# A change to a kernel

A Trainium2 kernel in raw Bass. Each change is traced through the code before it is run; then its result is given, and at the end why.

## The inputs

From the reference program:

~~~python
kernel_name = 'mk_flamingo_gated_d1_seqx_r4_4e5f4d'
~~~

The reference program's inputs, by name, type and shape:

~~~text
x: float32 [8, 256, 512]
ctx_2048: float32 [8, 256, 512]
mask_BxS2_bk0: bool [8, 256]
g_xattn: float32 [1]
g_ffn: float32 [1]
L0_ffn_w_router: float32 [8, 512]
L0_ffn_w_gate: float32 [8, 192, 512]
L0_ffn_w_up: float32 [8, 192, 512]
L0_ffn_w_down: float32 [8, 512, 192]
~~~

## The kernel

This version passes the check below. Parts that the changes do not touch are left out, as marked.

~~~python
import concourse.bass as bass
from concourse import mybir
from concourse.alu_op_type import AluOpType as ALU
from contextlib import ExitStack, nullcontext
B, S, D = 8, 256, 512
T = B * S
E, I = 8, 192
NTK = 16
NT = 39
NTP = 40
NF = 2 * T // 128
KC = 4
DW = 520
NB = 5
# ... lines 15 to 32 stand in the diff
    AX = mybir.AxisListType
    x2s = nc.dram_tensor("x2s", [ROWS, DW], fp32, kind="Internal").ap()
    ctx = ExitStack()
    with ctx:
        def sb(name, shape, dt=fp32, where=None):
            return (where or ctx).enter_context(nc.sbuf_tensor(name, shape, dt))
        def pb(name):
            return ctx.enter_context(nc.psum_tensor(name, [128, 512], fp32))
        def sem(name):
            return ctx.enter_context(nc.semaphore(name))
        WGh = sb("WGh", [128, E, KC, 2 * I], f32r)
        WGl = sb("WGl", [128, E, KC, 2 * I], f32r)
        WD1h = sb("WD1h", [128, E, D], f32r)
        WD1l = sb("WD1l", [128, E, D], f32r)
        WD2 = sb("WD2", [128, E, D], f32r)
        WGhf = WGh[:].rearrange("p e k c -> p (e k c)")
        WGlf = WGl[:].rearrange("p e k c -> p (e k c)")
        CS = sb("CS", [128, 525])
        ident = CS[:, 0:128]
        io128 = CS[:, 128:256]
# ... lines 53 to 60 left out
        io40 = CS[:, 342:382]
# ... lines 62 to 65 left out
        tri = CB[:, 0:128]
        onesb = CB[:, 128:256]
# ... lines 68 to 73 stand in the diff
        nb2 = sb("nb2", [128, 16])
        mv1 = sb("mv1", [128, 16, 2])
        mv2 = sb("mv2", [128, 16, 2])
        st = sb("st", [128, 2, 6])
        nmx = sb("nmx", [128, 16])
        rsum = sb("rsum", [128, 16])
        rinv = sb("rinv", [128, 16])
        GB = sb("GB", [128, 10])
# ... lines 82 to 85 left out
        IXI = sb("IXI", [128, NTP], i32)
        ER = sb("ER", [1, NTP], i32)
# ... lines 88 to 95 stand in the diff
        CX = sb("CX", [128, 2, 2, DW], where=a)
        XL = sb("XL", [128, D], where=a)
        XLT = sb("XLT", [128, 2, KC, 128], where=a)
        P = sb("P", [128, 2, S], where=a)
        PT = sb("PT", [128, 2, 2, 128], where=a)
# ... lines 101 to 109 stand in the diff
        mb = sb("mb", [128, S + E], bf16, where=a)
        gr = sb("gr", [B, 2], where=a)
        gt = sb("gt", [B, 2], where=a)
        va = sb("va", [B, 1], where=a)
        gv = sb("gv", [B, 10], where=a)
# ... lines 115 to 124 left out
        Qi = sb("Qi", [128, 2, 2], i32, where=a)
        rr = sb("rr", [128, 2, 2], where=a)
        nti = sb("nti", [128, E], i32, where=a)
        ntf = sb("ntf", [128, E], where=a)
# ... lines 129 to 136 left out
        zz = P[:, 0, 0:NTP]
# ... lines 138 to 140 left out
        XG = sb("XG", [128, NX, DW], where=b_)
# ... lines 142 to 150 left out
        YT = sb("YT", [128, NB, D], where=b_)
# ... lines 152 to 155 left out
        PC, PTB = pb("PC"), pb("PTB")
        SC = [S0, S1]
        HV = DW // 2
        V0 = 512 - HV
        CW = PC[:, 16:32]
# ... lines 161 to 165 left out
        s_x = [sem(f"s_xb{i}") for i in range(NXT)]
        s_ct = [sem(f"s_ct{i}") for i in range(2)]
        s_cx = [sem(f"s_cx{i}") for i in range(2)]
        s_ws = [sem(f"s_ws{i}") for i in range(NST)]
# ... lines 170 to 177 left out
        s_st1 = sem("s_st1")
# ... lines 179 to 184 left out
        s_sc = sem("s_sc")
        s_mx = sem("s_mx")
# ... lines 187 to 189 left out
        s_pv = sem("s_pv")
        s_x2 = sem("s_x2")
# ... lines 192 to 197 stand in the diff
        s_wrc = sem("s_wrc")
        s_cwp = sem("s_cwp")
        s_cw = sem("s_cw")
# ... lines 201 to 208 left out
        s_cb = sem("s_cb")
        s_oh = sem("s_oh")
# ... lines 211 to 216 stand in the diff
        s_cnt = sem("s_cnt")
        s_tsb = sem("s_tsb")
# ... lines 219 to 238 left out
        s_cj = sem("s_cj")
        s_y = sem("s_y")
# ... lines 241 to 247 stand in the diff
                c = slice(1536 * e + 512 * n, 1536 * e + 512 * n + 512)
                return wgu[3 * e + n], WGlf[:, c].bitcast(fp32), WGhf[:, c], WGlf[:, c]
            if n == 4:
# ... lines 251 to 261 stand in the diff
        def _(sp):
            def loadx(k):
                if k >= NXT:
                    sp.wait_ge(s_so[(k - NXT) % 4], 16 * ((k - NXT) // 4 + 1))
                    sp.wait_ge(s_y2, k - NXT + 1)
                sp.dma_start(X[:, k % NXT, :], x[k // 2][:, k % 2, :]).then_inc(s_x[k % NXT], 16)
            def loadct(b):
                if b >= 2:
                    sp.wait_ge(s_sc, 2 * (b - 1))
                sp.dma_start(CT[:, b % 2, :, 0:S], ctxt[b]).then_inc(s_ct[b % 2], 16)
            def loadcx(b):
                if b >= 2:
                    sp.wait_ge(s_pv, 2 * (b - 1))
                sp.dma_start(CX[:, b % 2, :, 0:D], ctxn[b]).then_inc(s_cx[b % 2], 16)
# ... lines 276 to 283 stand in the diff
            sp.dma_start(mrow[:], mask).then_inc(s_m, 16)
            sp.dma_start(gr[:, :], gates).then_inc(s_m, 16)
            sp.dma_start(CB[:, :], cstb).then_inc(s_cb2, 16)
            sp.dma_start(WR[:, :, :], wr).then_inc(s_cb2, 16)
# ... lines 288 to 294 left out
            for u in units(1):
                loadw(u)
            for k in range(4, NXT):
                loadx(k)
            sp.wait_ge(s_z, 1)
            for i in range(NB):
                r = slice(T + 128 * i, T + 128 * i + 128)
                sp.dma_start(x2s[r, :], Z).then_inc(s_zd, 16)
                sp.dma_start(out[r, :], Z[:, 0:D]).then_inc(s_zd, 16)
            for s in range(STEPS + 2):
                if s % 2 == 1 and 2 <= (s + 1) // 2 < B:
                    loadct((s + 1) // 2)
                if s % 2 == 0 and 2 <= s // 2 < B:
                    loadcx(s // 2)
                if NXT <= s + 3 < NTK:
# ... lines 310 to 318 stand in the diff
                    sp.dma_start(rows(x2s, k)[:, 0:D], Y2[:, k % 2, :]).then_inc(s_sy[k % 2], 16)
                k = s - 3
# ... lines 321 to 331 stand in the diff
            pool.wait_ge(s_c, 16)
            last = [None]
# ... lines 334 to 336 left out
            def rstd(mv, k, rs, s_in, s_out):
                last[0] = (s_out, k + 1)
                pool.wait_ge(s_in, k + 1)
                pool.tensor_tensor(out=rs[:, k:k + 1], in0=mv[:, k, 1:2], in1=mhalf, op=ALU.pow).then_inc(s_out, 1)
            def lo(u):
                pool.wait_ge(s_wh, u + 1)
                _, raw, hi, low = wunit(u)
                half = part(u)[1] == 4
                p = slice(64, 128) if half else slice(0, 128)
                if half:
                    settle()
                pool.tensor_tensor(out=low, in0=raw[p], in1=hi[p].bitcast(fp32), op=ALU.subtract).then_inc(s_wl, 1)
                last[0] = (s_wl, u + 1)
                if half:
                    settle()
# ... lines 352 to 364 stand in the diff
            pool.wait_ge(s_zd, 32 * NB)
            pool.wait_ge(s_sy[0], 16 * 8)
# ... lines 367 to 381 left out
            def fence(j):
                with pool.If((turns[(j - 1) // 13] & (1 << (j - 1) % 13)) != 0):
# ... lines 384 to 387 left out
            turns = [pool.value_load(TN[0:1, g:g + 1], min_val=0, max_val=(1 << 13) - 1) for g in range(3)]
            live = tiles_of(pool)
            for j in range(NT):
                with lives(pool, live, j):
# ... lines 392 to 394 left out
                    pool.indirect_dma_start(out=out, out_offset=bass.IndirectOffsetOnAxis(ap=IXI[:, j:j + 1], axis=0),
                                            in_=YT[:, j % NB, :], in_offset=None, compute_op=ALU.add)\
# ... lines 397 to 404 stand in the diff
                    pool.wait_ge(s_add[j % NB], 16 * (j // NB + 1))
            for j in range(NT - NX, NT):
                with lives(pool, live, j - NX):
                    pool.wait_ge(s_g[j % NX], 16 * (j // NX + 1))
        @block.scalar
        def _(act):
            act.wait_ge(s_m, 32)
            act.activation(gt[:, :], gr[:, :], ACT.Tanh).then_inc(s_gt, 1)
            def ev1(k):
# ... lines 414 to 416 left out
                act.activation(XLT[:, k % 2, :, :], A0[:, :].rearrange("p (k c) -> p k c", k=KC), ACT.Copy)\
                    .then_inc(s_xt, 1)
            def exp(k):
# ... lines 420 to 426 stand in the diff
                if k >= 2:
                    act.wait_ge(s_pv, k - 1)
                act.activation(PT[:, k % 2, :, :], A1[:, 0:256].rearrange("p (k c) -> p k c", k=2),
                               ACT.Copy).then_inc(s_pt, 1)
            def xln(k):
# ... lines 432 to 434 left out
                act.activation(XL[:, :], X[:, k % NXT, :], ACT.Identity, bias=nb1[:, k:k + 1],
                               scale=rs1[:, k:k + 1]).then_inc(s_xl, 1)
            def x2ln(k):
                act.wait_ge(s_nb2, k + 1)
                if k == 0:
                    act.wait_ge(s_zd, 32 * NB)
                if k >= 2:
# ... lines 442 to 447 stand in the diff
            xln(0)
            for s in range(STEPS):
                if s < NTK:
# ... lines 451 to 460 stand in the diff
                    act.activation(e2[:, :, :], dd[:, :, :], ACT.Exp).then_inc(s_e2, 1)
                if 0 <= s - 3 < NTK:
                    x2ln(s - 3)
                if 0 <= s - 1 < NTK:
                    exp(s - 1)
                for u in units(s):
                    hi(u)
# ... lines 468 to 470 left out
            act.activation(EJ[:, :, :], PL[:, 0:NTP * E].rearrange("p (j e) -> p j e", e=E), ACT.Copy,
                           scale=GB[:, 8:9])\
                .then_inc(s_ej, 1)
            def xhi(j):
# ... lines 475 to 477 left out
                act.activation(XTh[:, j % 2, :, :], (A0, A1)[j % 2][:, :].rearrange("p (k c) -> p k c", k=KC),
                               ACT.Copy).then_inc(s_xh, 1)
            def silu(j):
# ... lines 481 to 483 left out
                act.activation(SG[:, j % 2, :], SC[j % 2][:, 0:I], ACT.Silu).then_inc(s_sg, 1)
            def hhi(j):
# ... lines 486 to 488 left out
                act.activation(HTh[:, j % 2, :, :], (PC, PTB)[j % 2][:, 0:256].rearrange("p (k c) -> p k c", k=2),
                               ACT.Copy).then_inc(s_hh, 1)
            def yev(j):
                act.wait_ge(s_dn, j + 1)
                act.wait_ge(s_cj, j + 1)
                if j >= NB:
                    act.wait_ge(s_add[j % NB], 16 * (j // NB))
# ... lines 496 to 514 stand in the diff
        @block.vector
        def _(dve):
            chain = [0]
            def link(ins):
                chain[0] += 1
                ins.then_inc(s_d, 1)
                dve.wait_ge(s_d, chain[0])
# ... lines 522 to 524 left out
            link(dve.memset(gv[:, :], 0.0))
            def mark(ins):
                chain[0] += 1
                ins.then_inc(s_d, 1)
# ... lines 529 to 546 stand in the diff
                    .then_inc(s_out, 1)
# ... lines 548 to 560 stand in the diff
                if k == 0:
                    dve.wait_ge(s_gb, 1)
                    dve.tensor_copy(GB[:, :], A1[:, 0:10]).then_inc(s_gbc, 1)
# ... lines 564 to 569 stand in the diff
                done[k] = n
                yield
            def x2(k):
                need(done[k])
                dve.wait_ge(s_pv, k + 1)
                xt = X[:, k % NXT, :]
                dve.wait_ge(s_xw, k + 1)
                dve.scalar_tensor_tensor(out=LG[:, k, :], in0=PV[:, V0 + D:V0 + DW], scalar=rinv[:, k:k + 1],
                                         in1=XW[:, k, :], op0=ALU.mult, op1=ALU.add).then_inc(s_lg, 1)
                dve.scalar_tensor_tensor(out=xt, in0=PV[:, V0:V0 + D], scalar=rinv[:, k:k + 1], in1=xt,
# ... lines 580 to 586 stand in the diff
                    n = mark(dve.max(out=mx[:, i, :], in_=LG[:, 2 * b + i, :]))
                    yield
                need(n)
                for i in range(2):
                    last = dve.max_index(out=ix[:, i, :], in_max=mx[:, i, :], in_values=LG[:, 2 * b + i, :])
                    if i == 0:
                        yield
                last.then_inc(s_lc, 1)
                yield
            def gap(b):
                if b:
                    dve.wait_ge(s_e2, b)
                n = mark(dve.tensor_tensor(dd[:, :, :], mx[:, :, 1:2], mx[:, :, 0:1], ALU.subtract))
                yield
                need(n)
                dve.wait_ge(s_rs2, 2 * b + 2)
                dve.tensor_tensor(dd[:, :, :], dd[:, :, :], rs2[:, 2 * b:2 * b + 2].unsqueeze(2), ALU.mult)\
                    .then_inc(s_dd, 1)
                yield
            def ranks(b):
                dve.wait_ge(s_lc, b + 1)
                n = mark(dve.tensor_tensor(OH[:, :, :, :], io8,
                                           ix[:, :, 0:2].unsqueeze(3).to_broadcast([128, 2, 2, E]), ALU.is_equal))
                yield
                need(n)
                dve.tensor_tensor(MS[:, b, :, :], OH[:, :, 0, :], OH[:, :, 1, :], ALU.add).then_inc(s_ms, 1)
                yield
                if b >= RB:
                    return
                dve.wait_ge(s_ms, b + 1)
                dve.wait_ge(s_rn, b + 1)
                n = mark(dve.tensor_tensor(Rt[:, :], Rn[:, b, :], MS[:, b, 0, :], ALU.add))
                yield
                need(n)
                dve.tensor_tensor(Rn[:, b + 1, :], Rt[:, :], MS[:, b, 1, :], ALU.add).then_inc(s_rn, 1)
                yield
            def slots(b):
                dve.wait_ge(s_cum, b + 1)
                dve.tensor_tensor(pr[:, :, :, :], OH[:, :, :, :],
                                  PC[:, 0:16].rearrange("p (i e) -> p i e", i=2).unsqueeze(2)
                                  .to_broadcast([128, 2, 2, E]), ALU.mult).then_inc(s_cr, 1)
                yield
                dve.wait_ge(s_cr, b + 1)
                n = mark(dve.reduce_sum(sl[:, :, :], pr[:, :, :, :], AX.X))
                yield
                need(n)
                n = mark(dve.tensor_scalar(Qi[:, :, :], sl[:, :, :], 1.0 / 128, -0.49609375, ALU.mult, ALU.add))
                yield
                need(n)
                n = mark(dve.scalar_tensor_tensor(out=rr[:, :, :], in0=Qi[:, :, :], scalar=-128.0, in1=sl[:, :, :],
                                                  op0=ALU.mult, op1=ALU.add))
# ... lines 638 to 651 stand in the diff
                dve.wait_ge(s_e2, b + 1)
                n = mark(dve.tensor_scalar(den[:, :, :], e2[:, :, :], 1.0, None, ALU.add))
                yield
                need(n)
                n = mark(dve.reciprocal(cc[:, :, 0:1], den[:, :, :]))
                yield
                need(n)
                n = mark(dve.tensor_tensor(cc[:, :, 1:2], cc[:, :, 0:1], e2[:, :, :], ALU.mult))
                yield
                need(n)
                n = mark(dve.tensor_tensor(pc[:, :, :, :], OH[:, :, :, :],
                                           cc[:, :, :].unsqueeze(3).to_broadcast([128, 2, 2, E]), ALU.mult))
                yield
                need(n)
                dve.tensor_tensor(comb[:, 2 * b:2 * b + 2, :], pc[:, :, 0, :], pc[:, :, 1, :], ALU.add)\
                    .then_inc(s_cb, 1)
                yield
            def tiles():
                dve.wait_ge(s_cnt, 1)
                n = mark(dve.tensor_scalar(nti[:, :], CN, 1.0 / 128, 0.49609375, ALU.mult, ALU.add))
                yield
                need(n)
                n = mark(dve.tensor_copy(ntf[:, :], nti[:, :]))
                yield
                need(n)
                n = mark(dve.tensor_tensor(pn[:, :, :], lte, ntf[:, :].unsqueeze(1).to_broadcast([128, 2, E]),
                                           ALU.mult))
                yield
                need(n)
                n = mark(dve.reduce_sum(sv[:, :], pn[:, :, :], AX.X))
                yield
                need(n)
                n = mark(dve.tensor_scalar(bad[:, :], sv[:, 1:2], lq, 1000.0, ALU.is_le, ALU.mult))
                yield
                need(n)
                n = mark(dve.scalar_tensor_tensor(out=jq[:, :], in0=sv[:, 0:1], scalar=lq, in1=bad[:, :],
                                                  op0=ALU.add, op1=ALU.add))
                yield
                need(n)
                dve.tensor_scalar(sel[:, :], io40, jq[:, 0:1], None, ALU.is_equal).then_inc(s_sel, 1)
                yield
            def braid(p, q):
                for _ in p:
                    next(q, None)
                    yield
                yield from q
            def queue(*parts):
                for p in parts:
                    yield from p
            side = []
            def weave(main, every):
                def step():
                    while side:
                        if next(side[0], side) is not side:
                            return
                        side.pop(0)
                wait = 0
                for _ in main:
                    for _ in range(wait):
                        step()
                    wait = 2 if every else 1
                while every > 1 and side:
                    step()
# ... lines 715 to 720 stand in the diff
                pass
            link(dve.tensor_reduce(va[:, :], mrow[:, :], AX.X, ALU.max))
            dve.tensor_scalar(mb[0:B, 0:S], mbf, va[:, 0:1], None, ALU.mult).then_inc(s_mb, 1)
            dve.wait_ge(s_gt, 1)
            link(dve.tensor_scalar(gv[:, 0:8], ident[0:B, 0:B], va[:, 0:1], gt[:, 0:1], ALU.mult, ALU.mult))
            dve.tensor_scalar(gv[:, 8:9], ident[0:B, 0:1], gt[:, 1:2], None, ALU.mult).then_inc(s_gv, 1)
            dve.wait_ge(s_wm, 1)
            for i in range(2):
                dve.scalar_tensor_tensor(out=CT[:, i, :, S:S + E], in0=WM.unsqueeze(1).to_broadcast([128, KC, E]),
                                         scalar=-1.0 / D, in1=WR[:, :, :], op0=ALU.mult, op1=ALU.add)\
# ... lines 731 to 741 stand in the diff
                    main.append(x2(s - 3))
                if s + 2 < NTK:
                    main.append(st1(s + 2))
                if 0 <= s - 3 < NTK:
                    main.append(nbias(mv2, rs2, nb2, s - 3, s_rs2, s_nb2))
                if 0 <= s - 1 < NTK:
# ... lines 748 to 770 stand in the diff
            dve.wait_ge(s_tab, B)
            dve.tensor_copy(Tsb[:, :], PTB[:, 0:128]).then_inc(s_sel, 1)
            dve.wait_ge(s_ixp, 1)
            link(dve.scalar_tensor_tensor(out=zz, in0=PC[:, 0:NTP], scalar=0.0, in1=padr, op0=ALU.is_equal,
                                          op1=ALU.mult))
            dve.scalar_tensor_tensor(out=IXI[:, :], in0=PC[:, 0:NTP], scalar=float(T), in1=zz,
                                     op0=ALU.add, op1=ALU.add).then_inc(s_ixi, 1)
            dve.wait_ge(s_erp, 1)
            dve.tensor_copy(ER[:, :], PO[0:1, 0:NTP]).then_inc(s_er, 1)
            dve.wait_ge(s_er, 1)
            link(dve.tensor_tensor(TF[:, :], ER[:, 1:40], ER[:, 0:39], ALU.not_equal))
# ... lines 782 to 788 stand in the diff
                dve.wait_ge(s_xh, j + 1)
                dve.tensor_tensor(XTl[:, j % 2, :, :], (A0, A1)[j % 2][:, :].rearrange("p (k c) -> p k c", k=KC),
                                  XTh[:, j % 2, :, :].bitcast(fp32), ALU.subtract).then_inc(s_xlo, 1)
            def mul(j):
# ... lines 793 to 795 left out
                dve.tensor_tensor(H[:, j % 2, 0:I], SG[:, j % 2, :], SC[j % 2][:, I:2 * I], ALU.mult)
                dve.tensor_tensor(H[:, j % 2, I:256], SG[:, j % 2, 128:I], SC[j % 2][:, I + 128:2 * I], ALU.mult)\
                    .then_inc(s_h, 1)
            def hlo(j):
                dve.wait_ge(s_hh, j + 1)
                dve.tensor_tensor(HTl[:, j % 2, :, :],
                                  (PC, PTB)[j % 2][:, 0:256].rearrange("p (k c) -> p k c", k=2),
                                  HTh[:, j % 2, :, :].bitcast(fp32), ALU.subtract).then_inc(s_hl, 1)
            def coef(j):
                if j >= 4:
# ... lines 806 to 823 stand in the diff
                for _ in range(n):
                    pe.matmul(S0[:, 0:128], m, m, start=True, stop=True)
# ... lines 826 to 832 left out
            def tp(k):
# ... lines 834 to 838 left out
                for c in range(2):
                    m = pe.transpose(A1[:, 128 * c:128 * c + 128],
                                     P[:, k % 2, 128 * c:128 * c + 128], ident)
                m.then_inc(s_tp, 1)
            def score(k):
                b = k // 2
                pe.wait_ge(s_xt, k + 1)
                pe.wait_ge(s_ct[b % 2], 16 * (b // 2 + 1))
                if k >= 2:
                    pe.wait_ge(s_ex, k - 1)
                    pe.wait_ge(s_xw, k - 1)
                o = SC[k % 2][:, 0:S + E]
                pe.matmul(o, idb[:, b:b + 1].to_broadcast([128, 128]), mb[:, :], start=True, stop=False)
# ... lines 852 to 855 left out
            def pv(k):
                b = k // 2
                pe.wait_ge(s_pt, k + 1)
                pe.wait_ge(s_cx[b % 2], 16 * (b // 2 + 1))
                if k:
                    pe.wait_ge(s_x2, k)
                pe.wait_ge(s_cw, b + 1)
                for h in range(2):
                    for c in range(2):
                        m = pe.matmul(PV[:, V0 + HV * h:V0 + HV * h + HV], PT[:, k % 2, c, :],
# ... lines 866 to 871 stand in the diff
                    for c in range(KC):
                        m = pe.matmul(CW[:, E * i:E * i + E], CT[:, b % 2, c, 128 * i:128 * i + 128],
                                      CT[:, b % 2, c, S:S + E], start=(c == 0), stop=(c == KC - 1))
                m.then_inc(s_cwp, 1)
            def cum(b):
# ... lines 877 to 879 left out
                pe.wait_ge(s_cw, min(b + 3, B))
# ... lines 881 to 891 left out
            def tab(b):
                for n in range(4):
                    pe.wait_ge(s_oh, 4 * b + n + 1)
                    m = pe.matmul(PTB[:, 0:128], TA[:, n, :], TB[:, n, :], start=(b == 0 and n == 0),
                                  stop=(b == B - 1 and n == 3))
# ... lines 897 to 900 left out
            for s in range(STEPS):
                if s < NTK:
                    t1(s)
                if s == 0:
                    pe.wait_ge(s_cb2, 32)
                    for c in range(KC):
                        m = pe.matmul(WM, ones64[:, 0:1].to_broadcast([128, 128]), WR[:, c, :], start=(c == 0),
# ... lines 908 to 910 left out
                if 0 <= s - 2 < NTK:
# ... lines 912 to 915 left out
                if 0 <= s - 1 < NTK:
                    score(s - 1)
                if s == 1:
                    pe.wait_ge(s_gv, 1)
# ... lines 920 to 929 stand in the diff
                if s >= 5 and s % 2 == 1 and (s - 5) // 2 < B:
                    cum((s - 5) // 2)
                if s == 2 * B + 3:
                    pe.wait_ge(s_x2, NTK)
                    for t in range(2 * RB, 2 * B):
                        pe.matmul(CN, onesb, MS[:, t // 2, t % 2, :], start=(t == 2 * RB), stop=False)
                    pe.matmul(CN, onesb, Rn[:, RB, :], start=False, stop=True).then_inc(s_cnt, 1)
                if s >= 6 and s % 2 == 0 and (s - 6) // 2 < B:
                    if s == 2 * B + 4:
                        pe.wait_ge(s_sel, 1)
# ... lines 940 to 952 stand in the diff
            def tx(j):
                pe.wait_ge(s_g[j % NX], 16 * (j // NX + 1))
# ... lines 955 to 960 left out
            def gu(j, e):
                if j >= 2:
                    pe.wait_ge(s_h, j - 1)
                o = SC[j % 2][:, 0:2 * I]
# ... lines 965 to 993 left out
                    .then_inc(s_dn, 1)
            tx(0)
# ... lines 996 to 1003 stand in the diff
                    if 0 <= j - AHEAD < NT - NF:
                        own[NF + j - AHEAD] = expert(NF + j - AHEAD)
                    if j == AHEAD + NT - NF:
                        live = tiles_of(pe)
# ... lines 1008 to 1012 left out
            for j in range(NF, NT + 1):
                with pe.If(live == j):
# ... lines 1015 to 1035 left out
def kernel(**inputs):
    import numpy as np
    import concourse.bacc as bacc
    from concourse.bass_utils import run_bass_kernel_spmd
    g = {k: np.asarray(v) for k, v in inputs.items()}
    x = np.ascontiguousarray(g["x"].reshape(B, 128, 2, D))
    ctx = g["ctx_2048"].reshape(B, 128, 2, D)
    ctxn = np.ascontiguousarray(ctx)
    ctxt = np.ascontiguousarray(ctx.reshape(B, 128, 2, KC, 128).transpose(0, 4, 3, 2, 1).reshape(B, 128, KC, S))
# ... lines 1045 to 1066 left out
    for name, v in arrays.items():
        feed[f"in_{name}"] = v
        args.append(nc.dram_tensor(f"in_{name}", v.shape, mybir.dt.from_np(v.dtype), kind="ExternalInput").ap())
    args.append(nc.dram_tensor("out_0", (ROWS, D), mybir.dt.float32, kind="ExternalOutput").ap())
# ... lines 1071 to 1073 left out
~~~

## The check

Each version is built for the chip and then run in the instruction-level simulator with its race detector on. The run must end, and the outputs must be finite and agree with the reference within bounds. A version can fail by a data race, a semaphore race, a deadlock, NaN or inf, wrong values, a read of memory that it has not written, or a refusal by the build. The simulator fills memory that was never written with NaN and refuses most reads of bytes that still belong to an earlier tile. The race detector takes semaphore waits and drains, with what follows from them, as order. Queue order serves between TensorE's matmuls and transposes, except in the row-tile case below; on another engine it does not order a compute instruction's write after an earlier compute instruction's read, whatever the distance. It also counts as data races, when nothing orders them, two engines on one PSUM bank and 32-partition quadrant, reads included; two matmuls from different row tiles of one tiling mode into one bank and quadrant; and two Pool instructions in which different Q7 cores both read or both write the same 16 partitions, the cores being counted from each operand's start partition. A wait on an engine's compute instruction covers its earlier compute instructions. Most reads of SBUF or PSUM bytes last written under another tensor's name are refused, padding included.

## Change 1, to the kernel above

~~~diff
--- before.py
+++ after.py
@@ -15,18 +15,16 @@
 ROWS = T + 128 * NB
 NU = 5 * E
 NST = 8
-SPLIT = [0, 1, 1] + [2] * 15 + [1] * 4
-NUA = NU - 4
-HOLD = [3, 5, 7, 9]
+PRE = 15
 NXT = 7
 EPS = 1e-5
 RB = 6
 AHEAD = 12
-SCALE = float(D) ** -0.5
 def flamingo(nc, x, ctxn, ctxt, mask, gates, wr, wgu, wd1, wd2, cst, cstb, out):
     fp32 = mybir.dt.float32
     f32r = mybir.dt.float32r
     bf16 = mybir.dt.bfloat16
+    f16 = mybir.dt.float16
     i32 = mybir.dt.int32
     u32 = mybir.dt.uint32
     ACT = mybir.ActivationFunctionType
@@ -68,6 +66,7 @@
         idb = CB[:, 256:264]
         ebr = CB[:, 264:272]
         WR = sb("WR", [128, KC, E])
+        WS = sb("WS", [128, 2, 512])
         rs1 = sb("rs1", [128, 16])
         rs2 = sb("rs2", [128, 16])
         nb1 = sb("nb1", [128, 16])
@@ -88,8 +87,9 @@
         TF = sb("TF", [1, 39])
         TW = sb("TW", [1, 39])
         TN = sb("TN", [1, 3], i32)
-        LN = sb("LN", [1, 1], i32)
-        lnf = sb("lnf", [1, 1])
+        LN = sb("LN", [1, 2], i32)
+        lnf = sb("lnf", [1, 2])
+        lat = sb("lat", [1, 5])
         a = ExitStack()
         X = sb("X", [128, NXT, D], where=a)
         CT = sb("CT", [128, 2, KC, S + E], where=a)
@@ -101,9 +101,9 @@
         Y2 = sb("Y2", [128, 2, D], where=a)
         XW = sb("XW", [128, NTK, E], where=a)
         LG = sb("LG", [128, NTK, E], where=a)
-        WS = sb("WS", [128, 2, 512], where=a)
-        TA = sb("TA", [128, 4, 128], f32r, where=a)
-        TB = sb("TB", [128, 4, 128], f32r, where=a)
+        TA = sb("TA", [128, 4, 128], f16, where=a)
+        TB = sb("TB", [128, 4, 128], f16, where=a)
+        ioh = sb("ioh", [128, 128], f16, where=a)
         Z = Y2[:].rearrange("p i d -> p (i d)")[:, 0:DW]
         mrow = sb("mrow", [B, S], mybir.dt.uint8, where=a)
         mbf = P[0:B, 0, :]
@@ -192,6 +192,8 @@
         s_st2 = sem("s_st2")
         s_rs2 = sem("s_rs2")
         s_y2 = sem("s_y2")
+        s_ioh = sem("s_ioh")
+        s_sw = sem("s_sw")
         s_wm = sem("s_wm")
         s_xw = sem("s_xw")
         s_lg = sem("s_lg")
@@ -211,6 +213,7 @@
         s_tab = sem("s_tab")
         s_wh = sem("s_wh")
         s_wl = sem("s_wl")
+        s_wd = sem("s_wd")
         s_so = [sem(f"s_so{i}") for i in range(4)]
         s_sy = [sem(f"s_sy{i}") for i in range(2)]
         s_scb = sem("s_scb")
@@ -241,7 +244,7 @@
         s_add = [sem(f"s_add{i}") for i in range(NB)]
         block = ctx.enter_context(nc.Block())
         def part(u):
-            return u // 5, (u % 5 if u < NU - 5 else (u - 1) % 5)
+            return u // 5, u % 5
         def wunit(u):
             e, n = part(u)
             if n < 3:
@@ -251,11 +254,17 @@
                 return wd2[e], WS[:, e % 2, :], WD2[:, e, :], WD2[64:128, e, :]
             return wd1[e], WD1l[:, e, :].bitcast(fp32), WD1h[:, e, :], WD1l[:, e, :]
         def units(s):
-            return range(*[min(NUA, sum(SPLIT[:max(0, n)])) for n in (s, s + 1)])
-        STEPS = NTK + 9
+            return [s - 1] if 1 <= s <= PRE else []
+        def due(e):
+            return 6 + 5 * (e - PRE // 5)
+        def split(u):
+            return (s_wl, u + 1) if u < PRE else (s_wd, u - PRE + 1)
+        STEPS = NTK + 5
         def tiles_of(eng):
             eng.wait_ge(s_ln, 1)
             return eng.value_load(LN[0:1, 0:1], min_val=NF, max_val=NT)
+        def crowded(eng):
+            return eng.value_load(LN[0:1, 1:2], min_val=0, max_val=1)
         def lives(eng, n, j):
             return eng.If(n > j) if j >= NF else nullcontext()
         @block.sync
@@ -276,8 +285,10 @@
             def rows(to, k):
                 return to[k // 2 * S:(k // 2 + 1) * S, :].rearrange("(p i) d -> p i d", i=2)[:, k % 2, :]
             def loadw(u):
+                if u >= NST:
+                    sp.wait_ge(s_wh, u - NST + 1)
                 if part(u)[1] == 4 and u >= 10:
-                    sp.wait_ge(s_wl, 5 * part(u)[0] - 5)
+                    sp.wait_ge(*split(u - 10))
                 sp.dma_start(wunit(u)[1], wunit(u)[0]).then_inc(s_ws[u % NST], 16)
             loadx(0)
             sp.dma_start(CS[:, :], cst).then_inc(s_c, 16)
@@ -310,9 +321,8 @@
                     loadx(s + 3)
                 for u in units(s + 2):
                     loadw(u)
-                if s == NTK + 3:
-                    for u in range(NUA, NU):
-                        loadw(u)
+                if NTK + 1 <= s < NTK + 7:
+                    loadw(PRE + s - NTK - 1)
                 k = s - 4
                 if 0 <= k < NTK:
                     sp.wait_ge(s_y2, k + 1)
@@ -321,11 +331,13 @@
                 if 0 <= k < NTK:
                     sp.wait_ge(s_x2, k + 1)
                     sp.dma_start(rows(out, k), X[:, k % NXT, :]).then_inc(s_so[k % 4], 16)
-                if s >= 8 and s % 2 == 0 and (s - 8) // 2 < B:
-                    b = (s - 8) // 2
+                if s >= 6 and s % 2 == 0 and (s - 6) // 2 < B:
+                    b = (s - 6) // 2
                     sp.wait_ge(s_cb, b + 1)
                     sp.dma_start(x2s[b * S:(b + 1) * S, D:DW].rearrange("(p i) d -> p i d", i=2),
                                  comb[:, 2 * b:2 * b + 2, :]).then_inc(s_scb, 16)
+            for u in range(PRE + 6, NU):
+                loadw(u)
         @block.gpsimd
         def _(pool):
             pool.memset(Z, 0.0).then_inc(s_z, 1)
@@ -352,13 +364,10 @@
             rstd(mv1, 0, rs1, s_st1, s_rs1)
             rstd(mv1, 1, rs1, s_st1, s_rs1)
             for s in range(STEPS):
-                if s != NTK + 2:
-                    for u in units(s - 1)[0:1]:
-                        lo(u)
+                for u in units(s - 1):
+                    lo(u)
                 if 0 <= s - 3 < NTK:
                     rstd(mv2, s - 3, rs2, s_st2, s_rs2)
-                for u in units(s - 1)[0 if s == NTK + 2 else 1:]:
-                    lo(u)
                 if s + 2 < NTK:
                     rstd(mv1, s + 2, rs1, s_st1, s_rs1)
             pool.wait_ge(s_ixi, 1)
@@ -397,8 +406,6 @@
                         .then_inc(s_add[j % NB], 16)
                     if j + NX < NT:
                         gather(j + NX)
-                    if j in HOLD:
-                        lo(NUA + HOLD.index(j))
             landed(NF)
             for j in range(NF, NT):
                 with lives(pool, live, j):
@@ -420,7 +427,7 @@
                 act.wait_ge(s_mx, k + 1)
                 if k >= 2:
                     act.wait_ge(s_tp, k - 1)
-                act.activation(P[:, k % 2, :], SC[k % 2][:, 0:S], ACT.Exp, bias=nmx[:, k:k + 1], scale=SCALE,
+                act.activation(P[:, k % 2, :], SC[k % 2][:, 0:S], ACT.Exp, bias=nmx[:, k:k + 1], scale=1.0,
                                accum_out=rsum[:, k:k + 1]).then_inc(s_ex, 1)
             def evp(k):
                 act.wait_ge(s_tp, k + 1)
@@ -442,6 +449,9 @@
                     act.wait_ge(s_sy[k % 2], 16 * (k // 2))
                 act.activation(Y2[:, k % 2, :], X[:, k % NXT, :], ACT.Identity, bias=nb2[:, k:k + 1],
                                scale=rs2[:, k:k + 1]).then_inc(s_y2, 1)
+            def cwcopy(b):
+                act.wait_ge(s_cwp, b + 1)
+                act.activation(CX[:, b % 2, :, D:DW], CW.rearrange("p (i e) -> p i e", i=2), ACT.Copy).then_inc(s_cw, 1)
             def hi(u):
                 act.wait_ge(s_ws[u % NST], 16 * (u // NST + 1))
                 act.activation(wunit(u)[2], wunit(u)[1], ACT.Copy).then_inc(s_wh, 1)
@@ -451,10 +461,12 @@
                     ev1(s)
                 if s + 1 < NTK:
                     xln(s + 1)
+                if s % 2 == 1 and s // 2 < B:
+                    cwcopy(s // 2)
                 if 0 <= s - 2 < NTK:
                     evp(s - 2)
-                if s == 2 * B + 3 or s >= 6 and s % 2 == 0 and (s - 6) // 2 < B - 1:
-                    b = (s - 5) // 2
+                if s == 2 * B + 2 or s >= 5 and s % 2 == 1 and (s - 5) // 2 < B - 1:
+                    b = (s - 4) // 2
                     act.wait_ge(s_dd, b + 1)
                     if b:
                         act.wait_ge(s_cb, b)
@@ -496,19 +508,21 @@
                 act.activation(YT[:, j % NB, :], (PO, PL)[j % 2][:, :], ACT.Copy, scale=cj[:, j % 4:j % 4 + 1])\
                     .then_inc(s_y, 1)
             xhi(0)
-            live = None
+            live, crowd = tiles_of(act), crowded(act)
+            with act.If(crowd != 0):
+                for u in range(PRE, NU):
+                    hi(u)
             for j in range(NT):
                 with lives(act, live, j):
                     silu(j)
-                    if j == AHEAD:
-                        live = tiles_of(act)
                     if j + 1 < NT:
                         xhi(j + 1)
                     if j >= 1:
                         yev(j - 1)
                     hhi(j)
-                    if j + 1 in HOLD:
-                        hi(NUA + HOLD.index(j + 1))
+                    if PRE + j < NU:
+                        with act.If(crowd == 0):
+                            hi(PRE + j)
             for j in range(NF, NT + 1):
                 with act.If(live == j):
                     yev(j - 1)
@@ -529,18 +543,18 @@
                 return chain[0]
             def need(n):
                 dve.wait_ge(s_d, n)
-            def stats(src, mv, k, s_out):
+            def stats(src, mv, k, s_out, by):
                 n = mark(dve.bn_stats(st[:, k % 2, :], src))
                 yield
                 need(n)
                 n = mark(dve.bn_aggr(mv[:, k, :], st[:, k % 2, :]))
                 yield
                 need(n)
-                dve.tensor_scalar(mv[:, k, 1:2], mv[:, k, 1:2], EPS, None, ALU.add).then_inc(s_out, 1)
+                dve.tensor_scalar(mv[:, k, 1:2], mv[:, k, 1:2], EPS, by, ALU.add, ALU.mult).then_inc(s_out, 1)
                 yield
             def st1(k):
                 dve.wait_ge(s_x[k % NXT], 16 * (k // NXT + 1))
-                yield from stats(X[:, k % NXT, :], mv1, k, s_st1)
+                yield from stats(X[:, k % NXT, :], mv1, k, s_st1, float(D))
             def nbias(mv, rs, nb, k, s_in, s_out):
                 dve.wait_ge(s_in, k + 1)
                 dve.tensor_scalar(nb[:, k:k + 1], mv[:, k, 0:1], rs[:, k:k + 1], -1.0, ALU.mult, ALU.mult)\
@@ -548,13 +562,7 @@
                 yield
             def rowmax(k):
                 dve.wait_ge(s_sc, k + 1)
-                n = mark(dve.reduce_max(nmx[:, k:k + 1], SC[k % 2][:, 0:S], AX.X))
-                yield
-                dve.tensor_scalar(XW[:, k, :], SC[k % 2][:, S:S + E], mv1[:, k, 1:2], rs1[:, k:k + 1],
-                                  ALU.mult, ALU.mult).then_inc(s_xw, 1)
-                yield
-                need(n)
-                dve.tensor_scalar(nmx[:, k:k + 1], nmx[:, k:k + 1], -SCALE, None, ALU.mult).then_inc(s_mx, 1)
+                dve.reduce_max(nmx[:, k:k + 1], SC[k % 2][:, 0:S], AX.X, negate=True).then_inc(s_mx, 1)
                 yield
             done = {}
             def norm(k):
@@ -564,6 +572,9 @@
                     dve.wait_ge(s_gbc, 1)
                 dve.wait_ge(s_ex, k + 1)
                 n = mark(dve.reciprocal(rinv[:, k:k + 1], rsum[:, k:k + 1]))
+                yield
+                dve.tensor_scalar(XW[:, k, :], SC[k % 2][:, S:S + E], mv1[:, k, 1:2], rs1[:, k:k + 1],
+                                  ALU.mult, ALU.mult).then_inc(s_xw, 1)
                 yield
                 need(n)
                 n = mark(dve.tensor_tensor(rinv[:, k:k + 1], rinv[:, k:k + 1], GB[:, k // 2:k // 2 + 1], ALU.mult))
@@ -580,7 +591,7 @@
                                          op0=ALU.mult, op1=ALU.add).then_inc(s_x2, 1)
                 yield
                 dve.wait_ge(s_x2, k + 1)
-                yield from stats(xt, mv2, k, s_st2)
+                yield from stats(xt, mv2, k, s_st2, 1.0)
             def top2(b):
                 dve.wait_ge(s_lg, 2 * b + 2)
                 for i in range(2):
@@ -638,14 +649,16 @@
                 yield
                 if b:
                     dve.wait_ge(s_tab, b)
-                dve.tensor_tensor(TA[:, :, :], io128.unsqueeze(1).to_broadcast([128, 4, 128]),
+                else:
+                    dve.wait_ge(s_ioh, 1)
+                dve.tensor_tensor(TA[:, :, :], ioh[:, :].unsqueeze(1).to_broadcast([128, 4, 128]),
                                   Qi[:, :, :].rearrange("p i k -> p (i k)").unsqueeze(2).to_broadcast([128, 4, 128]),
                                   ALU.is_equal)
                 yield
                 need(n)
                 for i in range(2):
                     for k in range(2):
-                        dve.tensor_scalar(TB[:, 2 * i + k, :], io128, rr[:, i, k:k + 1],
+                        dve.tensor_scalar(TB[:, 2 * i + k, :], ioh[:, :], rr[:, i, k:k + 1],
                                           tv[:, 2 * b + i:2 * b + i + 1], ALU.is_equal, ALU.mult).then_inc(s_oh, 1)
                         yield
             def coefs(b):
@@ -715,6 +728,7 @@
             for _ in st1(0):
                 pass
             dve.wait_ge(s_c, 16)
+            dve.tensor_copy(ioh[:, :], io128).then_inc(s_ioh, 1)
             dve.wait_ge(s_m, 32)
             link(dve.tensor_scalar(mbf, mrow[:, :], 1e30, -1e30, ALU.mult, ALU.add))
             for _ in nbias(mv1, rs1, nb1, 0, s_rs1, s_nb1):
@@ -731,11 +745,6 @@
                     .then_inc(s_wrc, 1)
             for _ in queue(st1(1), nbias(mv1, rs1, nb1, 1, s_rs1, s_nb1)):
                 pass
-            def cwcopy(b):
-                dve.wait_ge(s_cwp, b + 1)
-                dve.tensor_copy(CX[:, b % 2, :, D:DW], CW.rearrange("p (i e) -> p i e", i=2))\
-                    .then_inc(s_cw, 1)
-                yield
             for s in range(STEPS):
                 main = []
                 if 0 <= s - 3 < NTK:
@@ -748,23 +757,15 @@
                     main.append(rowmax(s - 1))
                 if s + 2 < NTK:
                     main.append(nbias(mv1, rs1, nb1, s + 2, s_rs1, s_nb1))
-                if s % 2 == 1 and s // 2 < B:
-                    main.append(cwcopy(s // 2))
                 if 0 <= s - 1 < NTK:
                     main.append(norm(s - 1))
-                if s >= 5 and s % 2 == 1 and (s - 5) // 2 < B:
-                    side.append(top2((s - 5) // 2))
-                    side.append(ranks((s - 5) // 2))
-                    side.append(gap((s - 5) // 2))
-                    if (s - 5) // 2 == B - 1:
-                        side.append(coefs(B - 1))
-                if s >= 6 and s % 2 == 0 and (s - 6) // 2 < B:
-                    side.append(slots((s - 6) // 2))
-                    if (s - 6) // 2 < B - 1:
-                        side.append(coefs((s - 6) // 2))
-                if s == 2 * B + 4:
-                    side[:] = [braid(queue(*side), tiles())]
-                weave(queue(*main), (s >= NTK) + (s >= NTK + 3))
+                if s >= 4 and s % 2 == 0 and (s - 4) // 2 < B:
+                    side += [top2((s - 4) // 2), ranks((s - 4) // 2), gap((s - 4) // 2)]
+                if s >= 5 and s % 2 == 1 and (s - 5) // 2 < B - 1:
+                    side += [coefs((s - 5) // 2), slots((s - 5) // 2)]
+                if s == 2 * B + 2:
+                    side.append(braid(slots(B - 1), queue(coefs(B - 1), tiles())))
+                weave(queue(*main), (s >= NTK) + (s >= NTK + 2))
             dve.wait_ge(s_sel, 1)
             dve.tensor_tensor(selE[:, :, :], sel[:, :].unsqueeze(2).to_broadcast([128, NTP, E]),
                               eq8.unsqueeze(1).to_broadcast([128, NTP, E]), ALU.mult).then_inc(s_sel, 1)
@@ -782,7 +783,9 @@
             link(dve.tensor_tensor(TW[:, :], TF[:, :], bit[0:1, :], ALU.mult))
             link(dve.reduce_sum(TF[:, 0:3], TW[:, :].rearrange("p (g b) -> p g b", g=3), AX.X))
             dve.tensor_copy(TN[:, :], TF[:, 0:3]).then_inc(s_tn, 1)
-            link(dve.reduce_sum(lnf[:, :], ntf[0:1, :], AX.X))
+            dve.reduce_sum(lnf[:, 0:1], ntf[0:1, :], AX.X)
+            link(dve.tensor_tensor(lat[:, :], ER[:, due(PRE // 5) - 1:due(E - 1):5], io40[0:1, PRE // 5:E], ALU.is_ge))
+            link(dve.reduce_max(lnf[:, 1:2], lat[:, :], AX.X))
             dve.tensor_copy(LN[:, :], lnf[:, :]).then_inc(s_ln, 1)
             dve.wait_ge(s_ej, 1)
             def xlo(j):
@@ -806,18 +809,27 @@
                     dve.wait_ge(s_y, j - 3)
                 link(dve.tensor_tensor(cj8[:, j % 2, :], XG[:, j % NX, D:DW], EJ[:, j, :], ALU.mult))
                 dve.reduce_sum(cj[:, j % 4:j % 4 + 1], cj8[:, j % 2, :], AX.X).then_inc(s_cj, 1)
+            def lo(u):
+                dve.wait_ge(s_wh, u + 1)
+                _, raw, hi, low = wunit(u)
+                p = slice(64, 128) if part(u)[1] == 4 else slice(0, 128)
+                dve.tensor_tensor(low, raw[p], hi[p].bitcast(fp32), ALU.subtract).then_inc(s_wd, 1)
             xlo(0)
-            live = None
+            live, crowd = tiles_of(dve), crowded(dve)
+            with dve.If(crowd != 0):
+                for u in range(PRE, NU):
+                    lo(u)
             for j in range(NT):
                 with lives(dve, live, j):
                     mul(j)
-                    if j == AHEAD:
-                        live = tiles_of(dve)
                     if j + 1 < NT:
                         xlo(j + 1)
                     dve.wait_ge(s_g[j % NX], 16 * (j // NX + 1))
                     coef(j)
                     hlo(j)
+                    if PRE + j < NU:
+                        with dve.If(crowd == 0):
+                            lo(PRE + j)
         @block.tensor
         def _(pe):
             def warm(n, m=CB[:, 0:128]):
@@ -866,6 +878,7 @@
                                       CX[:, b % 2, c, HV * h:HV * h + HV], start=(c == 0), stop=(c == 1))
                 m.then_inc(s_pv, 1)
             def cxw(b):
+                pe.wait_ge(s_ct[b % 2], 16 * (b // 2 + 1))
                 if b >= 3:
                     pe.wait_ge(s_cr, b - 2)
                 for i in range(2):
@@ -920,10 +933,7 @@
                     for h in range(2):
                         m = pe.matmul(A1[64 * h:64 * h + 64, 0:10], ones64[0:B, :], gv[:, :], start=True, stop=True)
                     m.then_inc(s_gb, 1)
-                if s % 2 == 1 and s // 2 < B:
-                    cxw(s // 2)
-                if 0 <= s - 2 < NTK:
-                    pv(s - 2)
+                    cxw(0)
                 if s == NTK + 2:
                     pe.wait_ge(s_pt, NTK)
                     warm(15)
@@ -940,13 +950,17 @@
                         pe.wait_ge(s_x2, NTK)
                         pe.matmul(PO[0:1, 0:NTP], eq, sel[:, :], start=True, stop=True).then_inc(s_erp, 1)
                     tab((s - 6) // 2)
+                if 0 <= s - 2 < NTK:
+                    pv(s - 2)
+                if s >= 2 and s % 2 == 0 and s // 2 < B:
+                    cxw(s // 2)
             pe.wait_ge(s_sel, 3)
             pe.matmul(PC[:, 0:NTP], Tsb[:, :], sel[:, :], start=True, stop=True).then_inc(s_ixp, 1)
             pe.matmul(PL[:, 0:NTP * E], onesb, selE[:, :, :].rearrange("p j e -> p (j e)"), start=True, stop=True)\
                 .then_inc(s_ejp, 1)
             warm(32)
             pe.wait_ge(s_er, 1)
-            pe.wait_ge(s_wl, NUA)
+            pe.wait_ge(s_wl, PRE)
             pe.wait_ge(s_ixi, 1)
             def expert(j):
                 return pe.value_load(ER[0:1, j:j + 1], min_val=0, max_val=E - 1)
@@ -996,8 +1010,8 @@
             own, live = {0: expert(0)}, None
             for j in range(NT):
                 with lives(pe, live, j):
-                    if j == NTK:
-                        pe.wait_ge(s_wl, NU)
+                    if j in [due(e) for e in range(PRE // 5, E)]:
+                        pe.wait_ge(s_wd, j - 1)
                     gu(j, own[j])
                     if j + 1 < NF:
                         own[j + 1] = expert(j + 1)
~~~

### Trace

1. Hunks, in order.
 - Constants: SPLIT, HOLD and SCALE go; PRE = 15.
 - WS leaves scope `a`; TA and TB become f16; `ioh`, `lat`, and wider LN and lnf are new; s_ioh, s_sw, s_wd are new.
 - `part`, `units`, `due`, `split`, `crowded`; STEPS = 21.
 - SP: loadw waits, tail loads, comb stores one pair earlier.
 - Pool: `lo` only for u < 15.
 - ACT: exp scale 1.0, cwcopy, e2 one step earlier, late `hi`.
 - DVE: statistics times D, negated reduce_max, XW in `norm`, ioh, side queue, `lat`, late `lo`.
 - PE: cxw earlier, pv after cum and tab, s_wd waits.

2. Scaling. mv1 holds D(var+eps), so rs1 = (D(var+eps))^-0.5 and the LN output carries 1/sqrt(D), which replaces SCALE. XW multiplies by mv1·rs1 = sqrt(D(var+eps)), restoring x minus mean. mv2 has `by` 1.0. nmx is minus the maximum, matching scale=1.0. Consistent.

3. Does XW collide on SC's bank? `dve.wait_ge(s_ex, k + 1)` puts it after ACT's exp; score(k+2) waits s_ex and s_xw k+1. warm(15) writes S0 after s_pt 16, which follows s_ex 16, s_mx 16, then rowmax(15), issued after XW(14). XW(15) reads S1. Closed.

4. Does ACT's cwcopy read bank PC while DVE reads PC[:, 0:16] in slots, or PE writes? cum(b) waits s_cw min(b+3, 8), so copies 0..b+2 are over before slots(b) starts. cxw(b+3) waits s_cr b+1, so slots(b) has read PC before copy b+3 can exist. cxw(b) follows pv(2b-2) in step 2b, which waits s_cw b: copy b-1 is over. Middle trip b=3: cxw(3) waits s_cr 1; cum(1) waits s_cw 4. Last: cum(5..7) wait s_cw 8. No overlap.

5. cwcopy(b) writes CX[:, b%2, :, D:DW], which pv(2b-3) read. pv(2b-3) is in PE step 2b-1, before cxw(b), and ACT waits s_cwp b+1. Ordered. loadcx writes only 0:D.

6. cxw(1) now runs at PE step 2, before score(2). Is its WR column block written? The wrc writes precede rowmax(0) on DVE; pv(0), earlier in that step, waits s_pt 1, which follows exp(0) and s_mx 1. CT data: cxw waits s_ct. loadct(b+2) waits s_sc 2(b+1), whose last score, 2b+1, is in PE step 2b+2, after cxw(b). Fine.

7. Side queue. Main yields per full step: x2 4, st1 3, nbias 1+1, rowmax 1, norm 3 = 13, giving 12 side steps. Per pair: top2 4, ranks 4, gap 2, coefs 5, slots 9 = 24. Step 2b+4 runs 2 leftovers of slots(b-1), then 10. Step 2b+5 runs coefs(b) and 7 of slots(b).
 - top2(b) needs LG(2b+1), issued before the first yield.
 - gap(b) needs s_rs2 2b+2; Pool step 2b+4 first does lo(2b+2), whose hi is in ACT step 2b+3, and of the gap results that step needs only dd(b-1).
 - coefs(b) needs e2(b), ACT step 2b+5, which needs gap(b) and cwcopy(b+2); its cxw needs s_cr b, from slots(b-1), done in step 2b+3.

8. Tail. Steps 14 and 15 have 9 yields, 8 side steps each. At s=15: ranks(5) 2, gap(5) 2, coefs(5) 4. ACT step 15 wants dd(5) before exp(14); gap(5) ends after main yield 5, and norm's s_ex wait is yield 7. Step 16 has 16 side steps: coefs 1, slots(5) 9, top2(6) 4, ranks(6) 2. Step 17: gap(6), coefs(6), slots(6) 1; its s_cum 7 comes from PE 17. Step 18 drains: slots(6), top2(7), ranks(7), gap(7), then the braid; s_cum 8 and s_cnt come from PE 19, which needs ranks(7) and x2(15), already issued. tab(6) at PE 18 gives s_tab 7. tab(7) at PE 20 needs s_sel 1 and s_oh 32. No cycle.

9. OH reuse: ranks(b+1) writes OH after s_lc b+2, incremented by a max_index issued after the whole of slots(b). e2 reuse: ACT waits s_cb b. TA reuse: s_tab b. ioh is written before s_ioh 1, awaited by slots(0). f16 holds 0..127; the values in `tv` lie in left-out lines, but `scalar=float(T)` added to them and zero meaning empty fit -2048..-1, exact in f16.

10. Weight units. hi(u) in ACT step u+1, lo(u) in Pool step u+2, u=0..14, ending at step 16 of 21. SP: u=15..20 at s=17..22, then 21..39. u=19 waits s_wl 10, u=24 s_wl 15, u=29 s_wd 5: each protects its WS slot. u=23 waits s_wh 16, from hi(15) in tile 0. WS is now outside `a`, so late loads do not hit XG or YT.

11. `lat`: due(3)-1 = 5, due(7) = 26, slice 5:26:5 gives 5 entries against io40 3..7. If none is crowded, expert e starts no earlier than tile due(e) = 6, 11, 16, 21, 26, where PE waits s_wd 5, 10, ..., 25. DVE issues lo(15..19) in tiles 0..4, so no deadlock.

12. Crowded: may tile 1 to 5 use expert 3 unsplit? DVE issues mul(0) after the whole `lo` block, so its increment, which PE awaits in th(0) before tile 1's matmuls, covers them. Only tile 0 has xlo before it, and that tile takes expert 3 or more only if 0, 1 and 2 are empty. In-place `low` and `raw`, and WD2[64:128] for n = 4, match exactly and wait s_wh.

13. Space: scope `a` loses WS and 4 KiB of tables, gaining 256 bytes; scope `b_` bears 4 KiB more. NX is left out, so no total forms; the weights take 147456 bytes of about 212992, leaving room by the visible names. lnf[:, 0:1] is unlinked, but the later links cover it.

14. Nothing above stays open. The riskiest new access is ACT's read of CW in bank PC, closed by cum's s_cw wait with cxw's s_cr wait; next is the tail of the side queue. The forecast is a pass.

Verdict before the run: it passes the check (chance of passing: 82 in 100).

### Result

The version passed the check. It also gave the right result on a Trainium2 chip.

## Why change 1 passed

A near version failed with a data race:

~~~text
RaceCondition: Single-core race (core 0)
READ(CT) without proper synchronization with prior op WRITE(CT) that updates s_ct0 to 32, but this READ only waited on s_ct0 >= 16. The prior op is SDMA packets on HWDGE queue of SP (qSPDynamicHW) engines 0,1,2,3,4,5,6,7,8,9,10,11,12,13,14,15 (#30 on engine 0).
Prior Instruction I-84 :  SP DMACopy wait:S[s_sc]>=2 out=[dt.float32@CT_set:[[2112, 128], [264, 4], [1, 256]]] in=[dt.float32@in_ctxt_set+262144:[[256, 512], [1, 1], [1, 256]]] queue=qSPDynamicHW mode=Copy oob_is_err=True cce_op=AluOpType.bypass single_packet=False ant_dge_precooked=False  update:S[s_ct0]+=16
[cut]
~~~

From that version to this one:

~~~diff
--- before.py
+++ after.py
@@ -450,4 +450,7 @@
                 act.activation(Y2[:, k % 2, :], X[:, k % NXT, :], ACT.Identity, bias=nb2[:, k:k + 1],
                                scale=rs2[:, k:k + 1]).then_inc(s_y2, 1)
+            def cwcopy(b):
+                act.wait_ge(s_cwp, b + 1)
+                act.activation(CX[:, b % 2, :, D:DW], CW.rearrange("p (i e) -> p i e", i=2), ACT.Copy).then_inc(s_cw, 1)
             def hi(u):
                 act.wait_ge(s_ws[u % NST], 16 * (u // NST + 1))
@@ -459,4 +462,6 @@
                 if s + 1 < NTK:
                     xln(s + 1)
+                if s % 2 == 1 and s // 2 < B:
+                    cwcopy(s // 2)
                 if 0 <= s - 2 < NTK:
                     evp(s - 2)
@@ -741,9 +746,4 @@
             for _ in queue(st1(1), nbias(mv1, rs1, nb1, 1, s_rs1, s_nb1)):
                 pass
-            def cwcopy(b):
-                dve.wait_ge(s_cwp, b + 1)
-                dve.tensor_copy(CX[:, b % 2, :, D:DW], CW.rearrange("p (i e) -> p i e", i=2))\
-                    .then_inc(s_cw, 1)
-                yield
             for s in range(STEPS):
                 main = []
@@ -752,6 +752,4 @@
                 if s + 2 < NTK:
                     main.append(st1(s + 2))
-                if s % 2 == 1 and s // 2 < B:
-                    main.append(cwcopy(s // 2))
                 if 0 <= s - 3 < NTK:
                     main.append(nbias(mv2, rs2, nb2, s - 3, s_rs2, s_nb2))
@@ -881,4 +879,5 @@
                 m.then_inc(s_pv, 1)
             def cxw(b):
+                pe.wait_ge(s_ct[b % 2], 16 * (b // 2 + 1))
                 if b >= 3:
                     pe.wait_ge(s_cr, b - 2)
~~~

The easiest place to break was the CT read in `cxw`. Before change 1, `cxw(s // 2)` ran at odd steps, after that step's `score`, whose `pe.wait_ge(s_ct[b % 2], 16 * (b // 2 + 1))` covered the same batch. After it, `cxw(b)` for b ≥ 1 ends step 2b, while `score(2b)` comes only in step 2b+1.

For b = 2, slot 0 had only been awaited to 16, for batch 0. `cxw(2)` must therefore see 32 itself, and the first added line of `cxw`, the same `s_ct` wait, makes it do so.

The near version lacks that line. Its message names the write with `updates s_ct0 to 32`, I-84 waiting `S[s_sc]>=2`, source offset 262144. One batch of `ctxt` is 128·4·256 = 131072 elements, so this is `loadct(2)`. The reader is cut; it is likely a matmul of `cxw(2)`.

The rule is in the message: unless its order follows from other waits or drains, a read needs a wait that reaches the write's own count. The Trainium skill's DMA page agrees that only the full increment means the data has landed.

Moving `cwcopy` to ACT is the other difference. It leaves the CT operands and their semaphore untouched. Reuse of the slot is safe too: `loadct(b+2)` waits `s_sc` 2(b+1), reached by `score(2b+1)`, which PE issues after `cxw(b)`.

The trace in hindsight. The forecast was right. Step 6 decided it: "CT data: cxw waits s_ct" names the line that the near version lacks, though step 14 ranked the CW read in bank PC as riskier.

Step 13 is false in "4 KiB of tables": TA and TB shrink from 2048 to 1024 bytes each, so scope `a` loses 2 KiB of tables, besides the 4 KiB of WS. The pass settles the space total that it left open.

Step 9 guessed the values of `tv` from `float(T)`, as it said. Step 12 relied on PE waiting for mul(0), in left-out lines, and left tile 0 with experts 0 to 2 empty open; the result does not show that case, not run as far as printed. So step 14 is false in "Nothing above stays open": these points of steps 9, 12 and 13 were open.

To carry over. When a reader of a DMA-filled, two-slot buffer is moved ahead of the instruction whose semaphore wait covered it, check that the reader itself waits for the count of its own batch, from the first load of each slot on.
